# A change to a kernel

A Trainium2 kernel in raw Bass. Each change is traced through the code before it is run; then its result is given, and at the end why.

## The inputs

From the reference program:

~~~python
kernel_name = 'mk_gnn_preln_d4_gnn_r32_1f10a5'
~~~

The reference program's inputs, by name, type and shape:

~~~text
x: float32 [3125, 32]
src: int32 [53125]
dst: int32 [53125]
edge_attr_16: float32 [53125, 16]
edge_type_20: int32 [53125]
L0_gnn_V1: float32 [8, 32, 32]
L0_gnn_a1: float32 [20, 8]
L0_gnn_loop1: float32 [32, 32]
L0_gnn_b1: float32 [32]
L0_gnn_V2: float32 [8, 32, 32]
L0_gnn_a2: float32 [20, 8]
L0_gnn_loop2: float32 [32, 32]
L0_gnn_b2: float32 [32]
L2_gnn_W1f: float32 [80, 64]
L2_gnn_b1f: float32 [64]
L2_gnn_W2f: float32 [64, 32]
L2_gnn_b2f: float32 [32]
L2_gnn_W1b: float32 [80, 64]
L2_gnn_b1b: float32 [64]
L2_gnn_W2b: float32 [64, 32]
L2_gnn_b2b: float32 [32]
L2_gnn_W1n: float32 [64, 64]
L2_gnn_b1n: float32 [64]
L2_gnn_W2n: float32 [64, 32]
L2_gnn_b2n: float32 [32]
L3_gnn_Wq: float32 [32, 32]
L3_gnn_Wk: float32 [32, 32]
L3_gnn_Wv: float32 [32, 32]
L3_gnn_Wo: float32 [32, 32]
~~~

## The kernel

This version passes the check below. Parts that the changes do not touch are left out, as marked.

~~~python
from contextlib import ExitStack
import concourse.bass as bass
from concourse import mybir
ALU = mybir.AluOpType
ACT = mybir.ActivationFunctionType
F32 = mybir.dt.float32
BF16 = mybir.dt.bfloat16
F16 = mybir.dt.float16
I32 = mybir.dt.int32
U32 = mybir.dt.uint32
AX_X = mybir.AxisListType.X
P = 128
N = 3125
E = 53125
R = 20
NBASIS = 8
F = 32
FE = 16
HID = 64
HEADS, DH = 4, 8
LN_EPS = 1e-5
NB = (N + P - 1) // P
NP_ = NB * P
# ... lines 24 to 34 stand in the diff
assert EC % (SG * SB) == 0
QJ = (NB // 4) * P + LAST
NEG = -1.0e30
OW = F + HEADS
BANK = 512
class Steps:
    def __init__(self, eng, sem, base=0):
        self.eng, self.sem, self.base, self.count = eng, sem, base, 0
    def done(self, instruction):
# ... lines 44 to 61 stand in the diff
        return stack.enter_context(nc.sbuf_tensor(name, shape, dt))
    def ps(stack, name, shape, dt=F32):
        return stack.enter_context(nc.psum_tensor(name, shape, dt))
    taken = []
    def sem(stack, name):
        taken.append(stack.enter_context(nc.semaphore(name)))
        return taken[-1]
# ... lines 69 to 79 left out
    with ctx:
# ... lines 81 to 86 left out
        s = {
            "ident": sb(ctx, "ident", [P, P]),
            "identb": sb(ctx, "identb", [P, P], BF16),
            "iota": sb(ctx, "iota", [P, P]),
            "ones": sb(ctx, "ones", [P, P]),
            "x": sb(ctx, "x_nodes", [P, NB * F]),
            "h": sb(ctx, "h_nodes", [P, NB * F]),
            "xc": sb(ctx, "x_centred", [P, NB * F]),
            "sq": sb(ctx, "x_squared", [P, NB * F]),
            "stat": sb(ctx, "ln_stats", [P, 4, NB]),
# ... lines 97 to 102 stand in the diff
        sort_edges(nc, a, s, d, sb, ps, sem)
        relational_layers(nc, a, s, d, sb, ps, sem)
        clear_semaphores()
# ... lines 106 to 113 left out
def sort_edges(nc, a, s, d, sb, ps, sem):
    with ExitStack() as st:
        stage = sb(st, "stage", [EP, EC, REC])
# ... lines 117 to 121 left out
        with ExitStack() as st2:
# ... lines 123 to 130 left out
            tot = sb(st2, "total_counts", [EP, NB])
            toti = sb(st2, "total_counts_int", [EP, NB], I32)
            tiles = sb(st2, "block_tiles", [EP, NB])
            upto = sb(st2, "tiles_up_to_block", [EP, NB])
# ... lines 135 to 151 left out
            with nc.Block() as block:
# ... lines 153 to 165 left out
                def _(pool):
                    pool.memset(s["ident"][:], 0.0).then_inc(consts, 1)
                    pool.memset(s["identb"][:], 0.0).then_inc(consts, 1)
                    pool.memset(s["ones"][:], 1.0).then_inc(consts, 1)
# ... lines 170 to 189 left out
                def _(dve):
# ... lines 191 to 216 left out
                    dve.tensor_tensor(off[:], off[:], run[:, 0:NB], ALU.subtract).then_inc(cols, 1)
# ... lines 218 to 228 left out
                    v.done(dve.scalar_tensor_tensor(out=row[:], in0=tmp2[:], scalar=float(T), in1=tmp[:],
                                                    op0=ALU.mult, op1=ALU.add))
                    dve.wait_ge(cols, 2)
                    v.done(dve.tensor_copy(uptoc[:], pcol[0:NB, 0:1]))
                    dve.wait_ge(consts, 9)
# ... lines 234 to 239 stand in the diff
                def _(pe):
                    pe.wait_ge(consts, 9)
                    pe.wait_ge(counts_ready, 1)
                    pe.matmul(pcnt[:, 0:NB], s["ones"][0:EP, :], cnt[:], start=True, stop=True)
                    pe.matmul(pcnt[:, NB:2 * NB], below[0:EP, :], cnt[:], start=False, stop=True,
                              skip_group_check=True).then_inc(counts_ready, 1)
# ... lines 246 to 251 left out
        with ExitStack() as st2:
# ... lines 253 to 259 left out
            with nc.Block() as block:
                @block.gpsimd
                def _(pool):
                    front["pool"](pool)
                    with pool.Fori(0, EC // (SG * SB)) as it:
                        for g in range(SB):
                            pool.wait_ge(rows_ready, it * SB + g + 1)
                            pool.sem_inc(go, 1)
                            pool.wait_ge(index_ready, it * SB + g + 1)
                            pool.sem_inc(go, 1)
# ... lines 270 to 276 left out
                def _(act):
                    def copies(i, first):
                        for g in range(SB):
                            if not first:
                                act.wait_ge(sent[g], i * (16 * SG))
                            act.copy(sbuf[g][:], stage[:, bass.ds((i * SB + g) * SG, SG), :]).then_inc(rows_ready, 1)
# ... lines 283 to 287 left out
                def _(dve):
                    def copies(i, first):
                        for g in range(SB):
                            if not first:
                                dve.wait_ge(sent[g], i * (16 * SG))
                            dve.tensor_copy(ibuf[g][:], row[:, bass.ds((i * SB + g) * SG, SG)]).then_inc(index_ready, 1)
# ... lines 294 to 303 left out
    with ExitStack() as st:
        f = sb(st, "index_scratch", [P, T])
        back = sem(st, "records_back")
        vs = sem(st, "index_steps")
# ... lines 308 to 319 left out
def norm_vector(dve, s, v, ln_var, ln_std):
# ... lines 321 to 328 left out
    dve.tensor_scalar(stat[:, 1, :], stat[:, 0, :], 1.0 / F, LN_EPS, ALU.mult, ALU.add).then_inc(ln_var, 1)
    dve.wait_ge(ln_std, 1)
    v.done(dve.reciprocal(stat[:, 3, :], stat[:, 2, :]))
    v.done(dve.scalar_tensor_tensor(out=h3, in0=c3, scalar=0.0, in1=bc(3), op0=ALU.max, op1=ALU.mult))
# ... lines 333 to 335 left out
def transpose_nodes(pe, s, pt, h_ready, turned, taken):
    pe.wait_ge(h_ready, 1)
    for c in range((NB + 3) // 4):
        if c >= 2:
            pe.wait_ge(taken, c - 1)
# ... lines 341 to 349 left out
TURNS = (NB + 3) // 4
def table_stage(nc, a, s, d, sb, ps, sem, st, layer):
    half = R * F // 2
# ... lines 353 to 358 left out
    py = [[ps(st, f"p_message{layer}{i}{j}", [P, BANK]) for j in range(2)] for i in range(2)]
    x_in, x_zeroed, w_in, wstep, w_ready = (sem(st, f"{n}{layer}") for n in ("x_in", "x_zeroed", "w_in", "wsteps", "w_ready"))
    h_ready, vs, ln_var, ln_std = (sem(st, f"{n}{layer}") for n in ("h_ready", "vsteps", "ln_var", "ln_std"))
    turned, taken, made = (sem(st, f"{n}{layer}") for n in ("turned", "taken", "messages_made"))
# ... lines 363 to 426 left out
def add_up_pass(nc, s, sb, ps, sem, name, table, index, init, finish):
    with ExitStack() as st:
        rows = [sb(st, f"{name}_rows{b}", [P, G, F]) for b in range(BUFS)]
        ibuf = [sb(st, f"{name}_index{b}", [P, G], U32) for b in range(BUFS)]
        hot = [sb(st, f"{name}_onehot{b}", [P, G, P]) for b in range(BUFS)]
        acc = ps(st, f"{name}_acc", [P, 2 * BANK])
        gathered = [sem(st, f"{name}_gathered{b}") for b in range(BUFS)]
        indexed, hot_ready, used, go = (sem(st, f"{name}_{n}") for n in ("indexed", "onehot_ready", "used", "waits"))
        parts = init(st, acc)
        with nc.Block() as block:
# ... lines 437 to 459 left out
            def _(pe):
                pe.sem_inc(used, BUFS)
                parts["pe"](pe)
                regs = [pe.alloc_register(f"{name}_col{t}") for t in range(G)]
# ... lines 464 to 479 left out
def clear_acc(pe, s, zeros, banks):
    for bank in banks:
        pe.matmul(bank, s["ones"][0:1, :], zeros[0:1, :], start=True, stop=True, skip_group_check=True)
def relational_layers(nc, a, s, d, sb, ps, sem):
# ... lines 484 to 515 left out
    layer(2, lambda st, acc: residual_norm(nc, s, d, sb, ps, sem, "a", acc))
def residual_norm(nc, s, d, sb, ps, sem, tag, acc):
    with ExitStack() as st:
        vs, ln_var, ln_std, h_ready, h_out = (sem(st, f"{n}_{tag}") for n in
                                              ("res_steps", "ln_var", "ln_std", "h_ready", "h_out"))
        with nc.Block() as block:
            @block.vector
            def _(dve):
# ... lines 524 to 526 left out
                dve.sem_inc(h_ready, 1)
# ... lines 528 to 536 left out
def sum_layer(nc, a, s, d, sb, ps, sem):
    with ExitStack() as st0:
        zeros = sb(st0, "sum_zeros", [1, BANK])
# ... lines 540 to 547 left out
        with nc.Block() as block:
            @block.vector
            def _(dve):
                dve.memset(zeros[:], 0.0).then_inc(zeroed, 1)
        add_up_pass(nc, s, sb, ps, sem, "sum", d["nodes"], s["idx_src"], init,
                    lambda st, acc: residual_norm(nc, s, d, sb, ps, sem, "b", acc))
def to_row(ap, n):
# ... lines 555 to 560 stand in the diff
        b2 = sb(st, "flow_b2", [P, 2 * F])
        Wn1 = sb(st, "node_w1", [2 * F, HID])
        bn1 = sb(st, "node_b1", [HID, 1])
# ... lines 564 to 566 left out
        zeros = sb(st, "flow_zeros", [1, BANK])
# ... lines 568 to 570 left out
        with ExitStack() as st2:
# ... lines 572 to 578 left out
            hot = [sb(st2, f"flow_onehot{b}", [P, G, P]) for b in range(BUFS)]
            X = [sb(st2, f"flow_x{b}", [P, G, XW]) for b in range(BUFS)]
            OT = sb(st2, "flow_onehot_turned", [P, G, P])
# ... lines 582 to 584 left out
            rest = [sb(st2, f"flow_rest{b}", [P, G, F]) for b in range(BUFS)]
            parts = [sb(st2, f"flow_parts{b}", [P, G, 3, F], BF16) for b in range(BUFS)]
            S = [sb(st2, f"flow_by_q{b}", [P, G, 3, 4 * F], BF16) for b in range(BUFS)]
            J = [sb(st2, f"flow_onehot_j{b}", [P, G, QJ], BF16) for b in range(BUFS)]
            pOT = ps(st2, "p_onehot_turned", [P, BANK])
            pXT = ps(st2, "p_x_turned", [P, BANK])
            pH = ps(st2, "p_hidden", [P, BANK])
            pQ = ps(st2, "p_dst_rows", [P, BANK])
# ... lines 593 to 599 left out
            with nc.Block() as block:
                @block.sync
                def _(sp):
# ... lines 603 to 610 left out
                    sp.dma_start(b2[:, 0:F], to_row(a["L2_gnn_b2f"], F).to_broadcast([P, F])).then_inc(w_in, 16)
                    sp.dma_start(b2[:, F:2 * F], to_row(a["L2_gnn_b2b"], F).to_broadcast([P, F])).then_inc(w_in, 16)
# ... lines 613 to 625 left out
                def _(dve):
# ... lines 627 to 639 left out
                    for q in range(4):
                        dve.scalar_tensor_tensor(out=qm[:, :, q], in0=sf[:], scalar=float(q), in1=s["rec"][:, :, ONE],
                                                 op0=ALU.is_equal, op1=ALU.mult)
# ... lines 643 to 649 stand in the diff
                            for t in range(G):
                                pool.indirect_dma_start(
                                    out=X[b][:, t, 0:F], out_offset=None, in_=d["nodes"],
                                    in_offset=bass.IndirectOffsetOnAxis(ap=ibuf[b][:, t:t + 1], axis=0))\
                                    .then_inc(gathered[b], 16)
                @block.vector
                def _(dve):
                    MS = 4
                    def indices_and_onehots(i, g, b):
                        dve.wait_ge(used, g + 1)
                        dve.tensor_copy(ibuf[b][:], s["idx_src"][:, bass.ds(g * G, G)]).then_inc(indexed, 1)
# ... lines 661 to 669 left out
                    def messages(i, g, b):
                        v = Steps(dve, ms, g * MS)
                        dve.wait_ge(m_done, g + 1)
                        dve.tensor_tensor(M[b][:], pH[:, 0:2 * G * F].rearrange("p (t f) -> p t f", f=2 * F),
                                          b2[:].unsqueeze(1).to_broadcast([P, G, 2 * F]), ALU.add).then_inc(m_taken, 1)
# ... lines 675 to 681 left out
                        dve.tensor_tensor(parts[b][:, :, 2, :], rest[b][:], parts[b][:, :, 1, :], ALU.subtract)\
                            .then_inc(msg_ready, 1)
                        dve.wait_ge(msg_ready, g + 1)
                        for k in range(3):
                            last = dve.tensor_tensor(
                                S[b][:, :, k, :].rearrange("p t (q f) -> p t q f", q=4),
                                parts[b][:, :, k, :].unsqueeze(2).to_broadcast([P, G, 4, F]),
                                qm[:, bass.ds(g * G, G), :].unsqueeze(3).to_broadcast([P, G, 4, F]), ALU.mult)
                        last.then_inc(s_ready, 1)
                    def step(i, k):
# ... lines 692 to 698 stand in the diff
                        act.wait_ge(xt_done, g + 1)
                        act.copy(X[b][:, :, 2 * F:XW], s["rec"][:, bass.ds(g * G, G), 0:FE + 1]).then_inc(ea_copied, 1)
                    def turned(i, g, b):
                        act.wait_ge(ot_done, g + 1)
                        act.copy(OT[:].rearrange("p t e -> p (t e)"), pOT[:]).then_inc(ot_copied, 1)
# ... lines 704 to 707 left out
                        act.copy(XT[:], pXT[0:XW, :]).then_inc(xt_copied, 1)
                        act.wait_ge(h_done, g + 1)
                        act.activation(H[:], pH[:], ACT.Relu).then_inc(hid_ready, 1)
# ... lines 711 to 717 stand in the diff
                    def col(b, t):
                        return pe.snap(regs[b][t], min_val=0, max_val=(NB - 1) * F)
# ... lines 720 to 748 left out
                    def add_up(i, g, b, t):
                        if t == 0:
                            pe.wait_ge(msg_ready, g + 1)
# ... lines 752 to 762 left out
                    pe.sem_inc(used, BUFS)
                    pe.sem_inc(xt_done, BUFS)
                    pe.sem_inc(m_taken, 1)
                    clear_acc(pe, s, zeros, [x[:, i * BANK:(i + 1) * BANK] for x in (accF, accB) for i in range(2)])
                    def step(i, k):
                        stage(turn_onehots, i, k, 0)
                        stage(add_up, i, k, 2, 0)
                        stage(pick_destinations, i, k, 0)
                        stage(add_up, i, k, 2, 1)
                        stage(turn_inputs, i, k, 0)
                        stage(add_up, i, k, 2, 2)
# ... lines 774 to 780 stand in the diff
            px = [ps(st2, f"p_node{i}", [P, BANK]) for i in range(2)]
            po = ps(st2, "p_node_out", [P, 2 * BANK])
            vs, b_ready, b_turned, b_taken, t_turned, t_taken, h_done, h_ready, o_done, ln_var, ln_std, x_ready, h_out = (
                sem(st2, f"node_{n}") for n in ("steps", "back_ready", "back_turned", "back_taken", "turned", "taken",
                                                "hidden_done", "hidden_ready", "out_done", "ln_var", "ln_std",
                                                "x_ready", "h_out"))
            with nc.Block() as block:
                @block.vector
                def _(dve):
# ... lines 790 to 804 left out
                    dve.wait_ge(o_done, 1)
# ... lines 806 to 817 left out
                def _(pool):
                    pool.memset(HT[HID:HID + 1, :], 1.0).then_inc(x_ready, 1)
                @block.tensor
                def _(pe):
                    pe.wait_ge(b_ready, 1)
                    for c in range(TURNS):
# ... lines 824 to 826 left out
                        pe.transpose(px[c % 2][0:n, 0:P], back[:, c * P:c * P + n], s["ident"][:]).then_inc(b_turned, 1)
                    pe.wait_ge(b_taken, TURNS)
# ... lines 829 to 845 left out
                    pe.wait_ge(h_ready, TURNS)
                    pe.wait_ge(x_ready, 1)
                    for b in range(NB):
                        last = pe.matmul(po[:, b * F:(b + 1) * F], HT[:, b * P:(b + 1) * P], Wn2[:],
                                         start=True, stop=True)
# ... lines 851 to 857 stand in the diff
        w_in = sem(st, "att_weights_in")
# ... lines 859 to 864 stand in the diff
                sem(st2, f"att_{n}") for n in
                ("turned", "taken", "qkv_done", "q_taken", "kv_out", "kv_taken", "h_ready", "w_sent"))
            with nc.Block() as block:
                @block.sync
                def _(sp):
# ... lines 870 to 872 left out
                    sp.wait_ge(kv_taken, TURNS)
# ... lines 874 to 877 left out
                def _(dve):
                    dve.sem_inc(h_ready, 1)
                    copy_transposed(dve, dve.tensor_copy, s, pt, turned, taken)
                    for c in range(TURNS):
                        n = min(4, NB - 4 * c)
                        dve.wait_ge(q_done, c + 1)
# ... lines 884 to 892 stand in the diff
                    pe.wait_ge(taken, TURNS)
                    pe.wait_ge(w_in, 64)
                    for c in range(TURNS):
                        if c >= 2:
                            pe.wait_ge(q_taken, c - 1)
                            pe.wait_ge(kv_taken, c - 1)
                        for b in range(4 * c, min(4 * c + 4, NB)):
                            last = pe.matmul(pp[c % 2][:, 3 * F * (b % 4):3 * F * (b % 4 + 1)],
# ... lines 901 to 910 stand in the diff
            rest = sb(st2, "att_scores_rest", [P, G, HEADS])
# ... lines 912 to 932 stand in the diff
                def _(pool):
                    pool.memset(pick[:], 0.0).then_inc(pre, 1)
                    pool.wait_ge(pre, 1)
                    n = 1
                    for k in range(3):
                        for t in range(G):
                            v = pick[:, t * HEADS:(t + 1) * HEADS, :]
                            pool.affine_select(out=v, in_=v, compare_op=ALU.not_equal, fill=1.0,
                                               base=-((t * 3 + k) * HEADS), pattern=[[-1, HEADS], [0, P]],
                                               channel_multiplier=1).then_inc(pre, 1)
# ... lines 943 to 948 stand in the diff
                    with pool.Fori(0, ROUNDS) as i:
                        for b in range(BUFS):
                            pool.wait_ge(indexed, i * BUFS + b + 1)
                            pool.sem_inc(go, 1)
# ... lines 953 to 958 left out
                def _(dve):
                    VS = 5
                    def indices_and_onehots(i, g, b):
                        dve.wait_ge(o_done, g + 1)
                        dve.tensor_copy(ibuf[b][:], s["idx_src"][:, bass.ds(g * G, G)]).then_inc(indexed, 1)
# ... lines 964 to 967 left out
                    def scores(i, g, b):
# ... lines 969 to 979 left out
                        dve.tensor_tensor(part[b][:, :, 2, :], rest[:], part[b][:, :, 1, :], ALU.subtract)\
                            .then_inc(parts_ready, 1)
                    def maxima(i, g, b):
# ... lines 983 to 1007 stand in the diff
                        act.wait_ge(ot_done, g + 1)
                        flat = lambda x: x[:].rearrange("p t e -> p (t e)")
                        act.copy(flat(OT[b]), pOT[:]).then_inc(ot_copied, 1)
                        act.activation(flat(away[b]), pOT[:], ACT.Identity, scale=-NEG, bias=negb[:, 0:1])\
                            .then_inc(ot_copied, 1)
                    def parts(i, g, b):
                        act.wait_ge(parts_turned, g + 1)
                        act.copy(partT[b][:], pP[0:3 * G * HEADS, 0:P]).then_inc(parts_copied, 1)
                    def exponentials(i, g, b):
# ... lines 1017 to 1023 stand in the diff
                        act.copy(O[:, bass.ds(g * G, G), :].rearrange("p t w -> p (t w)"), pO[:, 0:G * OW])\
                            .then_inc(o_copied, 1)
                    act.sem_inc(max_kept, BUFS)
                    def step(i, k):
                        stage(parts, i, k, 1)
                        stage(exponentials, i, k, 3)
# ... lines 1030 to 1051 stand in the diff
                        pe.sem_inc(go_pe, 1)
                        pe.transpose(pP[0:3 * G * HEADS, 0:P], part[b][:].rearrange("p t k h -> p (t k h)"),
                                     s["identb"][:]).then_inc(parts_turned, 1)
                    def masked_scores(i, g, b, t):
# ... lines 1056 to 1062 stand in the diff
                            last = pe.matmul(r[:, h, :], pick[:, t * HEADS + h, :], partT[b][:],
# ... lines 1064 to 1095 stand in the diff
            dblk = sb(st2, "tile_blocks", [1, T + 1])
            edge = sb(st2, "block_edges", [1, 2 * T])
            m1 = sb(st2, "max_so_far", [P, HEADS, T])
            m2 = sb(st2, "max_of_block", [P, HEADS, T])
            w = sb(st2, "tile_weight", [P, T, HEADS])
# ... lines 1101 to 1121 stand in the diff
                    v.done(dve.tensor_tensor(edge[:, 1:T], dblk[:, 1:T], dblk[:, 0:T - 1], ALU.not_equal))
                    v.done(dve.tensor_scalar(edge[:, 1:T], edge[:, 1:T], NEG, None, ALU.mult))
                    dve.tensor_copy(edge[:, T:2 * T - 1], edge[:, 1:T]).then_inc(e_ready, 1)
# ... lines 1125 to 1130 stand in the diff
                    v.done(last)
                    for h in range(HEADS):
                        last = dve.tensor_tensor_scan(m2[:, h, ::-1], end[:, ::-1], m1[:, h, ::-1], 2 * NEG,
                                                      ALU.add, ALU.max)
                    v.done(last)
                    dve.tensor_tensor(w[:], tmax[:], m2[:].rearrange("p h t -> p t h"), ALU.subtract).then_inc(gap, 1)
# ... lines 1137 to 1147 stand in the diff
                                      a3[:, :, 0:F].rearrange("p b (h e) -> p b h e", e=DH),
                                      den[:].unsqueeze(3).to_broadcast([P, NB, HEADS, DH]), ALU.mult)\
                        .then_inc(att_ready, 1)
                    for c in range(TURNS):
                        n = min(4, NB - 4 * c) * P
                        dve.wait_ge(turned, c + 1)
                        dve.tensor_copy(aT[:, 4 * P * c:4 * P * c + n], pe_[c % 2][0:F, 0:n]).then_inc(taken, 1)
                    dve.wait_ge(o_done, 1)
                    dve.tensor_tensor(s["x"][:], po[:, 0:NB * F], s["x"][:], ALU.add).then_inc(x_ready, 1)
                @block.scalar
                def _(act):
                    act.wait_ge(gap, 1)
                    act.activation(w[:], w[:], ACT.Exp).then_inc(wexp, 1)
# ... lines 1161 to 1182 stand in the diff
                            pe.wait_ge(taken, c - 1)
                        for b in range(4 * c, min(4 * c + 4, NB)):
                            last = pe.transpose(pe_[c % 2][0:F, (b % 4) * P:(b % 4 + 1) * P], att[:, b, :],
                                                s["ident"][:])
                        last.then_inc(turned, 1)
                    pe.wait_ge(taken, TURNS)
# ... lines 1189 to 1191 left out
                    last.then_inc(o_done, 1)
                @block.sync
                def _(sp):
                    sp.wait_ge(x_ready, 1)
                    sp.dma_start(out[0:(NB - 1) * P, :].rearrange("(b p) f -> p b f", p=P),
                                 s["x"][:, 0:(NB - 1) * F].rearrange("p (b f) -> p b f", f=F)).then_inc(x_out, 16)
                    sp.dma_start(out[(NB - 1) * P:N, :], s["x"][0:LAST, (NB - 1) * F:NB * F]).then_inc(x_out, 16)
                    sp.wait_ge(x_out, 32)
# ... lines 1200 to 1217 left out
~~~

## The check

Each version is built for the chip and then run in the instruction-level simulator with its race detector on. The run must end, and the outputs must be finite and agree with the reference within bounds. A version can fail by a data race, a semaphore race, a deadlock, NaN or inf, wrong values, a read of memory that it has not written, or a refusal by the build. The simulator fills memory that was never written with NaN and refuses most reads of bytes that still belong to an earlier tile.

## Change 1, to the kernel above

~~~diff
--- before.py
+++ after.py
@@ -24,11 +24,10 @@
 LAST = N - (NB - 1) * P
 EP, EC = 125, 425
 assert EP * EC == E
-G = 4
+G = 8
 BUFS = 4
 T = ((E - NB) // P + NB + BUFS * G - 1) // (BUFS * G) * (BUFS * G)
-NG = T // G
-ROUNDS = NG // BUFS
+ROUNDS = T // G // BUFS
 ONE, DSTL, SRC, TYPE, REC = FE, FE + 1, FE + 2, FE + 3, FE + 4
 SG = 5
 SB = 5
@@ -44,18 +43,25 @@
         instruction.then_inc(self.sem, 1)
         self.count += 1
         self.eng.wait_ge(self.sem, self.base + self.count)
-def pipeline(eng, step, lag):
+def pipeline(eng, rounds, step, lag):
     for k in range(BUFS):
         step(0, k)
-    with eng.Fori(1, ROUNDS) as i:
+    with eng.Fori(1, rounds) as i:
         for k in range(BUFS):
             step(i, k)
     for k in range(lag):
-        step(ROUNDS, k)
-def stage(function, i, k, behind, *more):
-    i, k = i + (k - behind) // BUFS, (k - behind) % BUFS
-    if not isinstance(i, int) or 0 <= i < ROUNDS:
-        function(i, i * BUFS + k, k, *more)
+        step(rounds, k)
+def stages(rounds):
+    def stage(function, i, k, behind, *more):
+        i, k = i + (k - behind) // BUFS, (k - behind) % BUFS
+        if not isinstance(i, int) or 0 <= i < rounds:
+            function(i, i * BUFS + k, k, *more)
+    return stage
+def split_parts(dve, v, parts, rest, x):
+    v.done(dve.tensor_copy(parts[0], x))
+    v.done(dve.tensor_tensor(rest, x, parts[0], ALU.subtract))
+    v.done(dve.tensor_copy(parts[1], rest))
+    return dve.tensor_tensor(parts[2], rest, parts[1], ALU.subtract)
 def build(nc, a, out):
     ctx = ExitStack()
     def sb(stack, name, shape, dt=F32):
@@ -97,6 +103,8 @@
             "hT": sb(ctx, "h_transposed", [F + 1, NP_]),
             "rec": sb(ctx, "records", [P, T, REC]),
             "dcol": sb(ctx, "dst_columns", [1, 2, T], I32),
+            "last_tile": sb(ctx, "last_tiles", [1, NB], I32),
+            "any_tile": sb(ctx, "any_tiles", [1, NB]),
             "idx_src": sb(ctx, "src_indices", [P, T], U32),
             "idx_msg": sb(ctx, "message_indices", [P, T], U32),
         }
@@ -234,6 +242,9 @@
                     dve.tensor_scalar(past[:], tno[:], uptoc[:, 0:1], None, ALU.is_ge).then_inc(tmap, 1)
                     dve.wait_ge(tmap, 2)
                     v.done(dve.tensor_scalar(dblk[:], pdb[0:1, 0:T], float(NB - 1), None, ALU.min))
+                    dve.tensor_scalar(s["any_tile"][:], tiles[0:1, :], 1.0, None, ALU.min)
+                    v.done(dve.tensor_scalar(tot[0:1, :], upto[0:1, :], -1.0, 0.0, ALU.add, ALU.max))
+                    dve.tensor_scalar(s["last_tile"][:], tot[0:1, :], float(OW), None, ALU.mult)
                     dve.tensor_scalar(s["dcol"][:, 0, :], dblk[:], float(F), None, ALU.mult)
                     dve.tensor_scalar(s["dcol"][:, 1, :], dblk[:], 1.0, None, ALU.mult)
                 @block.tensor
@@ -555,6 +566,9 @@
     return ap.rearrange("(z f) -> z f", z=1)
 def flow_layer(nc, a, s, d, sb, ps, sem):
     XW = 2 * F + FE + 1
+    G = 4
+    rounds = T // G // BUFS
+    stage = stages(rounds)
     with ExitStack() as st:
         W1 = sb(st, "flow_w1", [XW, 2 * HID])
         W2 = sb(st, "flow_w2", [2 * HID, 2 * F])
@@ -643,7 +657,7 @@
             with nc.Block() as block:
                 @block.gpsimd
                 def _(pool):
-                    with pool.Fori(0, ROUNDS) as i:
+                    with pool.Fori(0, rounds) as i:
                         for b in range(BUFS):
                             pool.wait_ge(indexed, i * BUFS + b + 1)
                             pool.sem_inc(go, 1)
@@ -692,7 +706,7 @@
                         stage(messages, i, k, 2)
                         stage(indices_and_onehots, i, k, 0)
                         stage(source_onehots, i, k, 2)
-                    pipeline(dve, step, 2)
+                    pipeline(dve, rounds, step, 2)
                 @block.scalar
                 def _(act):
                     def edges(i, g, b):
@@ -711,7 +725,7 @@
                     def step(i, k):
                         stage(edges, i, k, 0)
                         stage(turned, i, k, 0)
-                    pipeline(act, step, 0)
+                    pipeline(act, rounds, step, 0)
                 @block.tensor
                 def _(pe):
                     regs = [[pe.alloc_register(f"flow_col{b}{t}") for t in range(G)] for b in range(BUFS)]
@@ -774,7 +788,7 @@
                         stage(first_products, i, k, 0)
                         stage(add_up, i, k, 2, 3)
                         stage(second_products, i, k, 0)
-                    pipeline(pe, step, 2)
+                    pipeline(pe, rounds, step, 2)
         with ExitStack() as st2:
             FT = [sb(st2, f"flow_total_turned{i}", [2 * F, 4 * P]) for i in range(2)]
             HT = sb(st2, "node_hidden", [HID + 1, TURNS * 4 * P])
@@ -851,7 +865,7 @@
                     last.then_inc(o_done, 1)
 def attention_layer(nc, a, s, d, out, sb, ps, sem):
     with ExitStack() as st:
-        q = sb(st, "att_q", [P, NB * F])
+        q = sb(st, "att_q_parts", [P, 3, NB * F], BF16)
         Wo = sb(st, "att_wo", [F, F])
         tmax = sb(st, "tile_max", [P, T, HEADS])
         O = sb(st, "tile_sums", [P, T, OW])
@@ -859,6 +873,9 @@
         with ExitStack() as st2:
             Wp = sb(st2, "att_wqkv", [F, 3 * F])
             kv = sb(st2, "att_kv", [P, NB * 2 * F])
+            q32 = sb(st2, "att_q", [P, NB * F])
+            qrest = sb(st2, "att_q_rest", [P, NB * F])
+            qs = sem(st2, "att_q_steps")
             pt = [ps(st2, f"p_att_turn{i}", [P, BANK]) for i in range(2)]
             pp = [ps(st2, f"p_att_qkv{i}", [P, BANK]) for i in range(2)]
             turned, taken, q_done, q_taken, kv_out, kv_taken, h_ready, w_sent = (
@@ -884,9 +901,12 @@
                         dve.tensor_copy(kv[:, 8 * F * c:8 * F * c + 2 * F * n].rearrange("p (b f) -> p b f", b=n),
                                         pp[c % 2][:, 0:3 * F * n].rearrange("p (b f) -> p b f", b=n)[:, :, F:3 * F])\
                             .then_inc(kv_taken, 1)
-                        dve.tensor_scalar(q[:, 4 * F * c:4 * F * c + F * n].rearrange("p (b f) -> p b f", b=n),
+                        dve.tensor_scalar(q32[:, 4 * F * c:4 * F * c + F * n].rearrange("p (b f) -> p b f", b=n),
                                           pp[c % 2][:, 0:3 * F * n].rearrange("p (b f) -> p b f", b=n)[:, :, 0:F],
                                           float(DH) ** -0.5, None, ALU.mult).then_inc(q_taken, 1)
+                    dve.wait_ge(q_taken, TURNS)
+                    v = Steps(dve, qs)
+                    v.done(split_parts(dve, v, [q[:, k, :] for k in range(3)], qrest[:], q32[:]))
                 @block.tensor
                 def _(pe):
                     transpose_nodes(pe, s, pt, h_ready, turned, taken)
@@ -901,10 +921,11 @@
                                              s["hT"][0:F, b * P:(b + 1) * P], Wp[:], start=True, stop=True)
                         last.then_inc(q_done, 1)
         with ExitStack() as st2:
+            PR = 4
             ibuf = [sb(st2, f"att_index{b}", [P, G], U32) for b in range(BUFS)]
-            hot = [sb(st2, f"att_onehot{b}", [P, G, P]) for b in range(BUFS)]
+            hot = [sb(st2, f"att_onehot{b}", [P, G, P], BF16) for b in range(BUFS)]
             KV = [sb(st2, f"att_kv_rows{b}", [P, G, 2 * F]) for b in range(BUFS)]
-            OT = [sb(st2, f"att_onehot_turned{b}", [P, G, P]) for b in range(BUFS)]
+            OT = [sb(st2, f"att_onehot_turned{b}", [P, G, P], BF16) for b in range(BUFS)]
             away = [sb(st2, f"att_mask{b}", [P, G, P], BF16) for b in range(BUFS)]
             prod = sb(st2, "att_products", [P, G, F])
             sc = [sb(st2, f"att_scores{b}", [P, G, HEADS]) for b in range(BUFS)]
@@ -912,21 +933,27 @@
             part = [sb(st2, f"att_score_parts{b}", [P, G, 3, HEADS], BF16) for b in range(BUFS)]
             partT = [sb(st2, f"att_parts_turned{b}", [3 * G * HEADS, P], BF16) for b in range(BUFS)]
             pick = sb(st2, "att_pick", [3 * G * HEADS, G * HEADS, P], BF16)
+            trest = sb(st2, "att_max_rest", [P, G, HEADS])
+            tpart = [sb(st2, f"att_max_parts{b}", [P, 3, G, HEADS], BF16) for b in range(BUFS)]
+            mrest = sb(st2, "att_messages_rest", [P, G, OW])
+            mpart = [sb(st2, f"att_message_parts{b}", [P, 3, G, OW], BF16) for b in range(BUFS)]
             gap = sb(st2, "att_gap", [P, G, HEADS])
             msg = [sb(st2, f"att_messages{b}", [P, G, OW]) for b in range(BUFS)]
             tm = [sb(st2, f"att_tile_max{b}", [P, G, HEADS]) for b in range(BUFS)]
             negb = sb(st2, "att_mask_bias", [P, 1])
-            pOT = ps(st2, "p_att_onehot", [P, BANK])
+            pOT = ps(st2, "p_att_onehot", [P, 2 * BANK], BF16)
             pQ = ps(st2, "p_att_rows", [P, BANK])
             pP = ps(st2, "p_att_parts", [P, 2 * BANK], BF16)
-            pR = [ps(st2, f"p_att_scores{t}", [P, BANK]) for t in range(G)]
+            pR = [ps(st2, f"p_att_scores{t}", [P, BANK]) for t in range(PR)]
             pO = ps(st2, "p_att_sums", [P, BANK])
             (indexed, hot_ready, go, ot_done, ot_copied, q_done, vs, parts_ready, parts_turned, parts_copied,
-             score_done, max_ready, rows_done, gap_ready, e_ready, msg_ready, o_done, o_copied, pre, max_kept, go_pe) = (
+             score_done, max_ready, rows_done, gap_ready, e_ready, msg_ready, o_done, o_copied, pre, max_kept, go_pe,
+             tparts_ready, mparts_ready, ts, mst) = (
                 sem(st2, f"attp_{n}") for n in
                 ("indexed", "hot_ready", "waits", "ot_done", "ot_copied", "q_done", "steps", "parts_ready",
                  "parts_turned", "parts_copied", "score_done", "max_ready", "rows_done", "gap_ready", "e_ready",
-                 "msg_ready", "o_done", "o_copied", "prepared", "max_kept", "tensor_waits"))
+                 "msg_ready", "o_done", "o_copied", "prepared", "max_kept", "tensor_waits",
+                 "max_parts", "message_parts", "max_steps", "message_steps"))
             gathered = [sem(st2, f"att_gathered{b}") for b in range(BUFS)]
             with nc.Block() as block:
                 @block.gpsimd
@@ -943,6 +970,7 @@
                             n += 1
                             pool.wait_ge(pre, n)
                     pool.memset(negb[:], NEG)
+            stage = stages(ROUNDS)
             with nc.Block() as block:
                 @block.gpsimd
                 def _(pool):
@@ -983,25 +1011,34 @@
                         dve.wait_ge(max_kept, g + 1)
                         for t in range(G):
                             dve.wait_ge(score_done, g * G + t + 1)
-                            dve.tensor_reduce(tm[b][:, t, :], pR[t][:].rearrange("p (h e) -> p h e", h=HEADS),
+                            dve.tensor_reduce(tm[b][:, t, :], pR[t % PR][:].rearrange("p (h e) -> p h e", h=HEADS),
                                               AX_X, ALU.max).then_inc(max_ready, 1)
+                    def maxima_parts(i, g, b):
+                        dve.wait_ge(max_ready, g * G + G + PR)
+                        v = Steps(dve, ts, g * 3)
+                        split_parts(dve, v, [tpart[b][:, k] for k in range(3)], trest[:], tm[b][:])\
+                            .then_inc(tparts_ready, 1)
                     def gaps(i, g, b):
                         dve.wait_ge(rows_done, g + 1)
                         dve.tensor_tensor(gap[:], sc[b][:], pO[:, 0:G * HEADS].rearrange("p (t h) -> p t h", h=HEADS),
                                           ALU.subtract).then_inc(gap_ready, 1)
                     def messages(i, g, b):
                         dve.wait_ge(e_ready, g + 1)
-                        dve.tensor_tensor(msg[b][:, :, 0:F].rearrange("p t (h e) -> p t h e", e=DH),
-                                          KV[b][:, :, F:2 * F].rearrange("p t (h e) -> p t h e", e=DH),
-                                          msg[b][:, :, F:OW].unsqueeze(3).to_broadcast([P, G, HEADS, DH]), ALU.mult)\
-                            .then_inc(msg_ready, 1)
+                        v = Steps(dve, mst, g * 4)
+                        v.done(dve.tensor_tensor(msg[b][:, :, 0:F].rearrange("p t (h e) -> p t h e", e=DH),
+                                                 KV[b][:, :, F:2 * F].rearrange("p t (h e) -> p t h e", e=DH),
+                                                 msg[b][:, :, F:OW].unsqueeze(3).to_broadcast([P, G, HEADS, DH]),
+                                                 ALU.mult))
+                        split_parts(dve, v, [mpart[b][:, k] for k in range(3)], mrest[:], msg[b][:])\
+                            .then_inc(mparts_ready, 1)
                     def step(i, k):
                         stage(maxima, i, k, 3)
+                        stage(maxima_parts, i, k, 3)
                         stage(scores, i, k, 1)
                         stage(gaps, i, k, 3)
                         stage(indices_and_onehots, i, k, 0)
                         stage(messages, i, k, 3)
-                    pipeline(dve, step, 3)
+                    pipeline(dve, ROUNDS, step, 3)
                 @block.scalar
                 def _(act):
                     def masks(i, g, b):
@@ -1017,7 +1054,7 @@
                         act.wait_ge(gap_ready, g + 1)
                         act.activation(msg[b][:, :, F:OW], gap[:], ACT.Exp).then_inc(e_ready, 1)
                     def keep_maxima(i, g, b):
-                        act.wait_ge(max_ready, g * G + 2 * G)
+                        act.wait_ge(max_ready, g * G + G + PR)
                         act.copy(tmax[:, bass.ds(g * G, G), :], tm[b][:]).then_inc(max_kept, 1)
                     def keep_sums(i, g, b):
                         act.wait_ge(o_done, g + 1 + BUFS)
@@ -1030,22 +1067,23 @@
                         stage(masks, i, k, 0)
                         stage(keep_maxima, i, k, 3)
                         stage(keep_sums, i, k, 3)
-                    pipeline(act, step, 3)
+                    pipeline(act, ROUNDS, step, 3)
                 @block.tensor
                 def _(pe):
                     regs = [pe.alloc_register(f"att_col{t}") for t in range(G)]
                     def turn_onehots(i, g, b):
                         pe.wait_ge(hot_ready, g + 1)
                         for t in range(G):
-                            last = pe.transpose(pOT[:, t * P:(t + 1) * P], hot[b][:, t, :], s["ident"][:])
+                            last = pe.transpose(pOT[:, t * P:(t + 1) * P], hot[b][:, t, :], s["identb"][:])
                         last.then_inc(ot_done, 1)
                     def pick_q(i, g, b):
                         pe.load(regs, s["dcol"][0:1, 0, bass.ds(g * G, G)])
                         pe.wait_ge(ot_copied, g * 2 + 2)
                         for t in range(G):
                             c = pe.snap(regs[t], min_val=0, max_val=(NB - 1) * F)
-                            last = pe.matmul(pQ[:, t * F:(t + 1) * F], OT[b][:, t, :], q[:, bass.ds(c, F)],
-                                             start=True, stop=True)
+                            for k in range(3):
+                                last = pe.matmul(pQ[:, t * F:(t + 1) * F], OT[b][:, t, :], q[:, k, bass.ds(c, F)],
+                                                 start=(k == 0), stop=(k == 2))
                         last.then_inc(q_done, 1)
                     def turn_parts(i, g, b):
                         pe.wait_ge(parts_ready, g + 1)
@@ -1056,7 +1094,7 @@
                         if t == 0:
                             pe.wait_ge(parts_copied, g + 1)
                         pe.wait_ge(max_ready, g * G + t + 1)
-                        r = pR[t][:].rearrange("p (h e) -> p h e", h=HEADS)
+                        r = pR[t % PR][:].rearrange("p (h e) -> p h e", h=HEADS)
                         pe.matmul(r, s["identb"][:], away[b][:, t, :].unsqueeze(1).to_broadcast([P, HEADS, P]),
                                   start=True, stop=False, skip_group_check=True)
                         for h in range(HEADS):
@@ -1064,32 +1102,35 @@
                                              start=False, stop=True, skip_group_check=True)
                         last.then_inc(score_done, 1)
                     def pick_maxima(i, g, b):
-                        pe.wait_ge(max_ready, g * G + 2 * G)
+                        pe.wait_ge(tparts_ready, g + 1)
                         pe.wait_ge(o_copied, g + 1)
                         for t in range(G):
-                            last = pe.matmul(pO[:, t * HEADS:(t + 1) * HEADS], OT[b][:, t, :],
-                                             tm[b][:, t, :], start=True, stop=True)
+                            for k in range(3):
+                                last = pe.matmul(pO[:, t * HEADS:(t + 1) * HEADS], OT[b][:, t, :],
+                                                 tpart[b][:, k, t, :], start=(k == 0), stop=(k == 2))
                         last.then_inc(rows_done, 1)
                     def add_up(i, g, b):
-                        pe.wait_ge(msg_ready, g + 1)
-                        for t in range(G):
-                            last = pe.matmul(pO[:, t * OW:(t + 1) * OW], hot[b][:, t, :], msg[b][:, t, :],
-                                             start=True, stop=True)
+                        pe.wait_ge(mparts_ready, g + 1)
+                        for t in range(G):
+                            for k in range(3):
+                                last = pe.matmul(pO[:, t * OW:(t + 1) * OW], hot[b][:, t, :], mpart[b][:, k, t, :],
+                                                 start=(k == 0), stop=(k == 2))
                         last.then_inc(o_done, 1)
                     pe.sem_inc(o_done, BUFS)
                     pe.sem_inc(o_copied, 1)
-                    pe.sem_inc(max_ready, G)
+                    pe.sem_inc(max_ready, PR)
                     def step(i, k):
-                        stage(masked_scores, i, k, 2, 0)
-                        stage(masked_scores, i, k, 2, 1)
+                        for t in range(PR):
+                            stage(masked_scores, i, k, 2, t)
                         stage(pick_q, i, k, 1)
-                        stage(masked_scores, i, k, 2, 2)
+                        for t in range(PR, G - 1):
+                            stage(masked_scores, i, k, 2, t)
                         stage(pick_maxima, i, k, 3)
-                        stage(masked_scores, i, k, 2, 3)
+                        stage(masked_scores, i, k, 2, G - 1)
                         stage(turn_parts, i, k, 1)
                         stage(turn_onehots, i, k, 0)
                         stage(add_up, i, k, 3)
-                    pipeline(pe, step, 3)
+                    pipeline(pe, ROUNDS, step, 3)
         with ExitStack() as st2:
             begin = sb(st2, "block_begins", [P, T])
             end = sb(st2, "block_ends", [P, T])
@@ -1101,21 +1142,21 @@
             den = sb(st2, "softmax_sum", [P, NB, HEADS])
             att = sb(st2, "attended", [P, NB, F])
             aT = sb(st2, "attended_turned", [F, NP_])
-            zeros = sb(st2, "att_zeros", [1, BANK])
-            acc = ps(st2, "att_acc", [P, 4 * BANK])
+            keep = sb(st2, "block_goes_on", [P, T])
+            anyt = sb(st2, "any_tile_rows", [P, NB])
+            a3 = sb(st2, "block_sums", [P, NB, OW])
+            pa = ps(st2, "p_any_tile", [P, BANK])
             pe_ = [ps(st2, f"p_att_t{i}", [P, BANK]) for i in range(2)]
             po = ps(st2, "p_att_out", [P, 2 * BANK])
-            vs, e_ready, rep, gap, wexp, weighed, summed, att_ready, turned, taken, o_done, x_ready, x_out = (
+            vs, e_ready, rep, gap, wexp, att_ready, turned, taken, o_done, x_ready, x_out = (
                 sem(st2, f"join_{n}") for n in ("steps", "edges_ready", "replicated", "gap_ready", "exp_ready",
-                                                "weighed", "summed", "att_ready", "turned", "taken", "out_done",
+                                                "att_ready", "turned", "taken", "out_done",
                                                 "x_ready", "x_out"))
-            A = 16
             O4 = O[:, :, 0:F].rearrange("p t (h e) -> p t h e", e=DH)
             with nc.Block() as block:
                 @block.vector
                 def _(dve):
                     v = Steps(dve, vs)
-                    v.done(dve.memset(zeros[:], 0.0))
                     v.done(dve.tensor_tensor(s["x"][:], s["x"][:], s["h"][:], ALU.add))
                     v.done(dve.tensor_copy(dblk[:, 0:T], s["dcol"][:, 1, :]))
                     v.done(dve.memset(edge[:], NEG))
@@ -1125,6 +1166,8 @@
                     dve.wait_ge(rep, 1)
                     v.done(dve.tensor_copy(begin[:], po[:, 0:T]))
                     v.done(dve.tensor_copy(end[:], po[:, BANK:BANK + T]))
+                    v.done(dve.tensor_scalar(keep[:], begin[:], 0.0, None, ALU.is_equal))
+                    v.done(dve.tensor_copy(anyt[:], pa[:, 0:NB]))
                     tb = lambda x, h: x[:, h, :]
                     for h in range(HEADS):
                         last = dve.tensor_tensor_scan(m1[:, h, :], begin[:], tmax[:, :, h], 2 * NEG, ALU.add, ALU.max)
@@ -1137,11 +1180,19 @@
                     dve.wait_ge(wexp, 1)
                     for lo in range(0, T, T // 2):
                         sl = slice(lo, lo + T // 2)
-                        v.done(dve.tensor_tensor(O4[:, sl], O4[:, sl], w[:, sl].unsqueeze(3)
-                                                 .to_broadcast([P, T // 2, HEADS, DH]), ALU.mult))
-                        dve.tensor_tensor(O[:, sl, F:OW], O[:, sl, F:OW], w[:, sl], ALU.mult).then_inc(weighed, 1)
-                    dve.wait_ge(summed, 1)
-                    a3 = acc[:, 0:NB * 2 * F].rearrange("p (b f) -> p b f", f=2 * F)
+                        dve.tensor_tensor(O4[:, sl], O4[:, sl], w[:, sl].unsqueeze(3)
+                                          .to_broadcast([P, T // 2, HEADS, DH]), ALU.mult)
+                        v.done(dve.tensor_tensor(O[:, sl, F:OW], O[:, sl, F:OW], w[:, sl], ALU.mult))
+                    for c in range(OW):
+                        last = dve.tensor_tensor_scan(O[:, :, c], keep[:], O[:, :, c], 0.0, ALU.mult, ALU.add)
+                    v.done(last)
+                    regs = [dve.alloc_register(f"last_tile{r}") for r in range(NB)]
+                    dve.load(regs, s["last_tile"][:])
+                    flat = O[:].rearrange("p t w -> p (t w)")
+                    for b in range(NB):
+                        at = dve.snap(regs[b], min_val=0, max_val=(T - 1) * OW)
+                        last = dve.tensor_scalar(a3[:, b, :], flat[:, bass.ds(at, OW)], anyt[:, b:b + 1], None, ALU.mult)
+                    v.done(last)
                     v.done(dve.tensor_scalar(den[:], a3[:, :, F:OW], 1.0e-16, None, ALU.max))
                     v.done(dve.reciprocal(den[:], den[:]))
                     dve.tensor_tensor(att[:].rearrange("p b (h e) -> p b h e", e=DH),
@@ -1161,22 +1212,10 @@
                 @block.tensor
                 def _(pe):
                     pe.wait_ge(e_ready, 1)
+                    pe.matmul(pa[:, 0:NB], s["ones"][0:1, :], s["any_tile"][:], start=True, stop=True)
                     pe.matmul(po[:, 0:T], s["ones"][0:1, :], edge[:, 0:T], start=True, stop=True)
                     pe.matmul(po[:, BANK:BANK + T], s["ones"][0:1, :], edge[:, T:2 * T], start=True, stop=True)\
                         .then_inc(rep, 1)
-                    clear_acc(pe, s, zeros, [acc[:, i * BANK:(i + 1) * BANK] for i in range(4)])
-                    regs = [pe.alloc_register(f"join_col{t}") for t in range(G)]
-                    for half in range(2):
-                        pe.wait_ge(weighed, half + 1)
-                        with pe.Fori(half * (NG // 2), (half + 1) * (NG // 2)) as g:
-                            pe.load(regs, s["dcol"][0:1, 0, bass.ds(g * G, G)])
-                            for t in range(G):
-                                c = pe.snap(regs[t], min_val=0, max_val=(NB - 1) * F)
-                                pe.matmul(acc[:, bass.ds(c * 2, OW)], s["ident"][:],
-                                          O[:, bass.ds(g * G + t, 1), :].rearrange("p t w -> p (t w)"),
-                                          start=False, stop=True, skip_group_check=True)
-                    pe.matmul(pe_[0][0:1, 0:1], s["ones"][0:1, 0:1], s["ones"][0:1, 0:1], start=True, stop=True)\
-                        .then_inc(summed, 1)
                     pe.wait_ge(att_ready, 1)
                     for c in range(TURNS):
                         if c >= 2:
~~~

### Trace

1. The hunks in order.
- Constants: G 4 to 8, NG dropped. `pipeline` takes `rounds`, `stage` comes from `stages(rounds)`, and `split_parts` is new.
- `s` gains `last_tile` [1,25] int32 and `any_tile` [1,25]; `sort_edges` fills both, using `tot` row 0 as scratch.
- Flow layer: local G=4, `rounds`, `stage`.
- Attention projection: `q` becomes three bf16 parts, split from `q32`.
- Attention pass: `hot`, `OT`, `pOT` become bf16. `pR` has PR=4 banks for G=8 tiles. New `tpart`, `mpart` and four semaphores.
- Attention DVE, ACT and PE steps: new thresholds on `max_ready`, new `maxima_parts`, PE order regrouped around PR.
- Join: PSUM accumulation becomes scans in `O` plus register-addressed reads; `acc`, `weighed`, `summed` go and `pa` arrives.

2. Constants. NB = 25 and LAST = 53. Old T = (414+25+15)//16*16 = 448; new T = (414+25+31)//32*32 = 448. Attention ROUNDS = 448/8/4 = 14, flow rounds = 448/4/4 = 28. Flow's shapes therefore stay as they were. The global G also feeds `add_up_pass`, whose loop lines are left out, so any use there of `pipeline` or `NG` cannot be judged.

3. `sort_edges`. `past` is `tno >= uptoc`, so `upto` includes the block's own tiles, and `upto - 1` is the block's last tile. `v.done` separates the write of `tot` row 0 from its read into `last_tile`. Empty blocks get index max(upto-1, 0) and `any_tile` 0. Padding tiles are clamped to block 24 but lie after its last real tile, so the later scan read leaves them out.

4. Projection. `dve.wait_ge(q_taken, TURNS)` precedes the split of `q32`. Inside `split_parts` the first three writes each wait through `v.done`, and the caller wraps the fourth. The subtracts see finished data.

5. PSUM in the attention pass. `pOT` is 1024 bf16 = 2048 bytes, one bank. `pQ`, `pP` and `pO` take one each and `pR` takes four: eight banks. `pO` needs 8*36 = 288 fp32, within a bank. Transposes have bf16 input, identity and output. `pick` uses 96 partitions. The k = 0,1,2 groups open and close one after another in a bank, so `start=(k == 0)` clears no group still open, as the Trainium skill's PSUM page requires.

6. SBUF. The printed `s` tensors come to 71000 bytes, attention's outer tensors to 76608, the inner ones to about 58760: roughly 206370. The Trainium skill's SBUF page gives about 208 KiB usable, 212992 bytes, which leaves more than 5 KiB.

7. Question: does the `max_ready` count protect four `pR` banks shared by eight tiles? PE starts it with `pe.sem_inc(max_ready, PR)`, i.e. 4, and each reduction adds 1. Tile (g, t) waits for `g * G + t + 1`. With j = 8g+t, the wait needs j-3 reductions, so the reduction of tile j-4 must be done. That is the previous user of `pR[t % PR]`, so the bank is protected. `maxima_parts` and `keep_maxima` wait for 8g+12, which is all eight reductions of g. The counts are right as counts.

8. Question: can those waits be met in the order in which the engines issue? For t >= 4, tile j-4 belongs to the same group g. PE runs `masked_scores` two steps behind, so group g is issued in step g+2. DVE runs `maxima` three steps behind, so group g is reduced in step g+3. PE in step k therefore needs DVE to have finished step k and entered step k+1. With G=4 the wait reached only the previous group, which DVE reduces at the start of the same step.

9. Step 2. PE issues masked (0,0..3) at `max_ready` = 4, then `pick_q` of group 1. Masked (0,4) waits for 5. DVE in step 2 has `scores` of group 1, whose `pick_q` PE has already issued, and `indices_and_onehots` of group 2, which needs `o_done` 3 against a starting 4. `gaps` and `messages` have group -1 and are skipped by `0 <= i < rounds`. DVE enters step 3 and reduces (0,0..7) as PE supplies them. `max_ready` reaches 12, and PE finishes step 2.

10. Step 3 on PE. Masked (1,0..3) need 9..12 and pass. `pick_q` of group 2 follows. Then `for t in range(PR, G - 1)` issues masked (1,4), which waits for 8+4+1 = 13. Only the reduction of (1,0) can bring it there. `stage(pick_maxima, i, k, 3)`, group 0, comes after masked (1,4), (1,5) and (1,6).

11. Step 3 on DVE. After `maxima` of 0, `maxima_parts` of 0 and `scores` of 2 comes `gaps` of group 0: `dve.wait_ge(rows_done, g + 1)`, i.e. 1. The printed increment of `rows_done` is the last matmul of `pick_maxima` for group 0. PE has not issued it, being held at masked (1,4). The reduction of (1,0) stands in DVE step 4, behind this `gaps`. Both queues issue in program order, so neither wait can be satisfied.

12. Could another engine break the cycle? ACT's `keep_maxima` raises `max_kept`, and its printed lines raise neither `max_ready` nor `rows_done`. PE's starting increments are `o_done`, `o_copied` and `max_ready` only. The cycle stands, and it does not depend on timing.

13. Join. `keep[0]` is 0, since `edge` is first filled with NEG. The largest read start is 447*36 = 16092, ending at 16128 = T*OW. `v.done` follows the scans and the block reads. `pa` precedes the `po` matmul that raises `rep`, and matmuls complete in order. No wait on `weighed` or `summed` remains in the printed lines. The limit on the 25 DVE registers is something the Trainium skill does not say.

14. Weighing. The certain fault is the cycle in the fourth pipeline step: PE holds at masked (1,4) for `max_ready` 13, and DVE holds at `gaps` of 0 for `rows_done` 1. A build refusal over registers or unseen lines is only possible. The forecast is a deadlock in the attention pass.

Verdict before the run: it deadlocks (chance of passing: 4 in 100).

### Result

The version deadlocked.

~~~text
DeadlockException: Deadlock detected!
simulate(): machine quiescent with 54 timeline(s) still parked — deadlock:
  core 0 I-6299: parked on SemWait { wait: SyncWait { sync_type: semaphore, id: 240, ant_name: Some("attp_indexed"), wait_mode: sem_ge_reg, wait_value: None, wait_reg: Some("Pool_tmp_6296") }, receive_overhead_ns: 8 }
  core 0 I-6423: parked on SemWait { wait: SyncWait { sync_type: semaphore, id: 252, ant_name: Some("attp_rows_done"), wait_mode: sem_ge_imm, wait_value: Some(1), wait_reg: None }, receive_overhead_ns: 7 }
[cut]
~~~

## Trying a fix

Steps 10 and 11 found this fault: the line parked on `attp_rows_done` for 1 is DVE's `gaps` of group 0, while PE holds at masked (1,4). A second edge stands behind it: `messages` needs `exponentials`, which ACT issues after `parts`, and `turn_parts` also follows the late tiles. Both must move ahead.

~~~diff
--- before.py
+++ after.py
@@ -1124,9 +1124,8 @@
                             stage(masked_scores, i, k, 2, t)
                         stage(pick_q, i, k, 1)
-                        for t in range(PR, G - 1):
+                        stage(pick_maxima, i, k, 3)
+                        stage(turn_parts, i, k, 1)
+                        for t in range(PR, G):
                             stage(masked_scores, i, k, 2, t)
-                        stage(pick_maxima, i, k, 3)
-                        stage(masked_scores, i, k, 2, G - 1)
-                        stage(turn_parts, i, k, 1)
                         stage(turn_onehots, i, k, 0)
                         stage(add_up, i, k, 3)
~~~

Before the late tiles PE now issues everything that DVE needs to finish its step: `pick_q`, `pick_maxima` and `turn_parts`. ACT can then raise `e_ready`, and DVE reaches the next reductions. `pP` stays guarded, since masked tile 0 waits for `parts_copied` first, and `pO` keeps its order. The risk is a second fault in the join that the deadlock hid, such as its 25 registers, or an unseen wait. A pass is more likely than not. Chance of passing: 77 in 100.

The patched version passed the check.

The run bears out the new order of PE's calls as a whole. The patched version was not run on a chip. No run tested moving `turn_parts` alone. "Both must move ahead" is too strong: issuing `exponentials` before `parts` in ACT's `step` would also open the second edge. The patch cures the cycle with no added wait. It keeps every masked score, but no longer places some of them between `pick_q`, `pick_maxima` and `turn_parts`.

## Why change 1 failed

The deciding rule comes from the code: the increment that meets a wait must not stand behind another wait that can be met only after the first one is passed. With four tiles and four banks, each masked score waited for a reduction of the previous group, which DVE issues at the start of the same step. With eight tiles, a late tile waits for a reduction of its own group, which stands one step later in DVE's queue, behind `gaps`, while PE issued the `pick_maxima` that `gaps` needs only after late tiles. The printed message shows the wait on `attp_rows_done`; PE's place at masked (1,4) follows from the code, since no line printed from the message names it.

A chip would hang too (not run): DVE's queue is strict FIFO and PE's matmuls stay in program order.

The trace in hindsight. The forecast before the first run, a deadlock in the attention pass, was right, and steps 10 and 11 decided it. Step 12 ruled out other increments from printed lines only; the deadlock bears it out.

Step 2's doubt about the global G in the unprinted loop of `add_up_pass` and step 13's doubt about 25 DVE registers are settled as far as building and simulating go, since the patched version keeps both and passes.

To carry over. When a change makes one group's tiles reuse a buffer within that group, as the PSUM banks here, place each engine's calls step by step: the call that frees the buffer must not be queued behind a wait that the blocked call's own queue has still to satisfy, directly or through a third engine.
